# A change to a kernel

A Trainium2 kernel in raw Bass. Each change is traced through the code before it is run; then its result is given, and at the end why.

## The inputs

From the reference program:

~~~python
kernel_name = 'mk_flamingo_gated_d1_seqx_r4_4faa87'
~~~

The reference program's inputs, by name, type and shape:

~~~text
x: float32 [8, 512, 256]
ctx_1024: float32 [8, 512, 256]
g_xattn: float32 [1]
g_ffn: float32 [1]
L0_xattn_wq: float32 [256, 256]
L0_xattn_bq: float32 [256]
L0_xattn_wk: float32 [256, 256]
L0_xattn_bk: float32 [256]
L0_xattn_wv: float32 [256, 256]
L0_xattn_bv: float32 [256]
L0_xattn_wo: float32 [256, 256]
L0_xattn_bo: float32 [256]
L0_xattn_pos_bias: float32 [512, 512]
L0_xattn_gamma: float32 [256]
L0_xattn_beta: float32 [256]
L0_xattn_w1: float32 [256, 1024]
L0_xattn_b1: float32 [1024]
L0_xattn_w2: float32 [1024, 256]
L0_xattn_b2: float32 [256]
L0_ffn_W_r: float32 [256, 256]
L0_ffn_W_k: float32 [256, 256]
L0_ffn_W_v: float32 [256, 256]
L0_ffn_mu_r: float32 [256]
L0_ffn_mu_k: float32 [256]
~~~

## The kernel

This version passes the check below. Parts that the changes do not touch are left out, as marked.

~~~python
from contextlib import ExitStack
import concourse.bass as bass
from concourse import mybir
F32 = mybir.dt.float32
F32R = mybir.dt.float32r
ALU = mybir.AluOpType
ACT = mybir.ActivationFunctionType
AX_X = mybir.AxisListType.X
P = 128
BATCH = 8
T = 512
D = 256
# ... lines 13 to 15 left out
TT = T // P
DC = D // P
HC = H // P
NQ = HC // 2
PAIR = 1024
HD = 6
WIN = 2 * P
# ... lines 23 to 34 left out
def flamingo_gated_block(nc, A_x, A_ctx, A_vec, A_rows, A_far, A_pos, A_wk, A_wq, A_wv, A_wo,
                         A_w1, A_w2, A_fk, A_fr, A_fv, out):
    ctx = ExitStack()
    with ctx:
        def sb(name, cols, dt=F32):
            return ctx.enter_context(nc.sbuf_tensor(name, [P, cols], dt))[:, :]
        def sem(name):
            return ctx.enter_context(nc.semaphore(name))
# ... lines 43 to 58 left out
        ew_hi = sb("ew_hi", TT * WIN, F32R)
        ew_lo = sb("ew_lo", TT * WIN, F32R)
# ... lines 61 to 87 left out
        x_in = sb("x_in", TT * D)
# ... lines 89 to 92 left out
        xr_hi, xr_lo = hid_hi[0], hid_lo[0]
# ... lines 94 to 96 left out
        KINDS = ("head", "mid", "ff", "fin")
# ... lines 98 to 105 left out
        ps = ctx.enter_context(nc.psum_tensor("ps", [P, 4 * PAIR], F32))
        def bank(pair, b=0, n=512):
            o = pair * PAIR + 512 * b
            return ps[:, o:o + n]
# ... lines 110 to 132 left out
        norm_done = {k: sem(f"norm_{k}_done") for k in ("head", "mid", "fin")}
        emb_bo_done, ff_sum_done = sem("emb_bo_done"), sem("ff_sum_done")
        a_scaled_done, a_rows_done = sem("a_scaled_done"), sem("a_rows_done")
        emb_done, emb_turned, emb_hi_done, emb_lo_done = (sem("emb_done"), sem("emb_turned"), sem("emb_hi_done"),
                                                          sem("emb_lo_done"))
# ... lines 138 to 142 left out
        den_done, num_done, den_read, recip_done = sem("den_done"), sem("num_done"), sem("den_read"), sem("recip_done")
# ... lines 144 to 148 left out
        beta_w1_done, b1_done = sem("beta_w1_done"), sem("b1_done")
        w1_done, hid_shifted, neg_b1_done = sem("w1_done"), sem("hid_shifted"), sem("neg_b1_done")
        hid_hi_done, hid_lo_done, w2_done, ff_half_done = (sem("hid_hi_done"), sem("hid_lo_done"), sem("w2_done"),
                                                           sem("ff_half_done"))
        x_beta_done, scaled_done, x1_done = sem("x_beta_done"), sem("scaled_done"), sem("x1_done")
        fin_turned, xn_t_done, delta_done = sem("fin_turned"), sem("xn_t_done"), sem("delta_done")
        xk_done, xr_done = sem("xk_done"), sem("xr_done")
        xk_hi_done, xk_lo_done, xr_hi_done, xr_lo_done = (sem("xk_hi_done"), sem("xk_lo_done"), sem("xr_hi_done"),
                                                              sem("xr_lo_done"))
        fk_done, fr_done, fv_done = sem("fk_done"), sem("fr_done"), sem("fv_done")
# ... lines 159 to 165 stand in the diff
        def most(count, top):
            return min(count, top) if isinstance(count, int) else count
        def has(n):
            return not isinstance(n, int) or 0 <= n < BATCH
        def f32(ap):
            return ap.bitcast(F32)
        def tile(ap, a, n=D):
            return ap[:, a * n:(a + 1) * n]
        def low(eng, dst, src, hi, ready, count, done):
            eng.wait_ge(ready, count)
            eng.tensor_tensor(dst, src, f32(hi), ALU.subtract).then_inc(done, 1)
# ... lines 177 to 183 stand in the diff
        def y_low(eng, n):
            low(eng, y_lo, y, y_hi, y_hi_done, n + 1, y_lo_done)
        def sq_low(eng, n):
            low(eng, sq_lo, xk, sq_hi, sq_hi_done, n + 1, sq_lo_done)
        def make_emb(eng, n, p):
            eng.wait_ge(ctx_landed, 16 * (n + 1))
            eng.wait_ge(norm_done["head"], TT * (n + 1))
            eng.tensor_tensor(emb[p], x_in, emb[p], ALU.add).then_inc(emb_done, 1)
        def is_last(n):
            return isinstance(n, int) and n == BATCH - 1
        def delta_of(eng, n):
            after(eng, out_stored, 16 * n)
            for c in range(DC):
                o = c * (T + 1)
                eng.wait_ge(xn_t_done, DC * n + c + 1)
                eng.tensor_tensor(tile(out_sb, c, T), xn_t[:, o + 1:o + 1 + T], xn_t[:, o:o + T],
                                  ALU.subtract).then_inc(delta_done, 1)
        def hid_of(n, q):
            if is_last(n) and q >= 2:
                return (hid[q % 2],) + ((emb_hi, emb_lo) if q == 2 else (ek_hi, ek_lo))
            return hid[q % 2], hid_hi[q % 2], hid_lo[q % 2]
        def hid_free(eng, n, q):
            if is_last(n) and q >= 2:
                eng.wait_ge(*((v_done, BATCH) if q == 2 else (wo_done, BATCH)))
# ... lines 208 to 214 stand in the diff
            return half(ap, h)[:, D * c:D * (c + 1)]
        def xn_half(h, shift):
            return xn_t.rearrange("p (c t) -> p c t", c=DC)[:, :, 2 * P * h + shift:2 * P * (h + 1) + shift]
        last_delta_t, last_xk_t, last_xr_t, last_y = hid[0], hid[1], gate_q, y
        def x1_of(n):
            return emb[BATCH % 2] if is_last(n) else x1
        def run_steps(eng, step):
            for n in range(1, BATCH):
                step(n, n % 2)
        def ew_window(j):
# ... lines 225 to 247 left out
        def _(sp):
            def batch_dma(sb_tile, dram, n):
                return sb_tile.rearrange("p (b a d) -> p b a d", b=1, a=TT), rows_of(dram, n)
            def load_x(n):
                after(sp, emb_done, n)
                sp.dma_start(*batch_dma(x_in, A_x, n)).then_inc(x_landed, 16)
# ... lines 254 to 257 left out
            def load_again(n):
                after(sp, x1_done, TT * n)
# ... lines 260 to 283 left out
            def step(i, p):
                if has(i - 1):
                    load_again(i - 1)
                if has(i + 2):
                    load_x(i + 2)
                    load_ctx(i + 2, p)
                if has(i - 2):
# ... lines 291 to 294 left out
            for h in range(2):
                sp.wait_ge(out_done, BATCH + h)
                sp.dma_start(rows_of(out, BATCH - 1)[:, :, 2 * h:2 * h + 2],
                             half(last_y, h).rearrange("p (b a d) -> p b a d", b=1, a=2)).then_inc(out_stored, 16)
            sp.wait_ge(out_stored, 16 * (BATCH + 1))
        @block.gpsimd
        def _(pool):
            def stats(kind, n):
# ... lines 303 to 306 left out
                pool.tensor_tensor(nm[kind], mvs[:, 0], minus_one, ALU.mult).then_inc(ve_done[kind], 1)
                pool.wait_ge(ve_done[kind], 2 * (n + 1))
                if kind == "ff":
                    after(pool, x1_done, TT * n)
# ... lines 311 to 314 left out
                pool.tensor_tensor(nmr[kind], nm[kind], rs[kind], ALU.mult).then_inc(nmr_done[kind], 1)
# ... lines 316 to 321 left out
            def scale_a(n, p):
# ... lines 323 to 325 left out
                with_row(a_rows[p], norm, gamma_rows, ALU.mult, a_scaled_done)
# ... lines 327 to 329 left out
            def unit_low(u):
                pool.wait_ge(w_hi_done, u + 1)
                pool.tensor_tensor(w_lo[u], stage[UNIT_STAGE[u]], f32(w_hi[u]), ALU.subtract).then_inc(w_lo_done[u], 1)
# ... lines 333 to 350 left out
            stats("head", 0)
# ... lines 352 to 362 left out
            for a in range(TT):
                v = tile(far_in, TT + a, FAR)
                pool.tensor_scalar(v, v, c_col[:, a:a + 1], None, ALU.mult).then_inc(far_masked, 1)
            stats("head", 1)
# ... lines 367 to 369 left out
            low(pool, emb_lo, xk, emb_hi, emb_raw_done, 1, emb_lo_done)
# ... lines 371 to 375 left out
            stats("head", 2)
            make_emb(pool, 2, 0)
            pool.wait_ge(dve_const, 4)
            def step(i, p):
                a, b, d, e = i - 2, i - 1, i + 1, i + 2
                ev_low(i)
                if has(a):
# ... lines 383 to 385 left out
                if has(d):
                    emb_plus_bo(d, 1 - p)
                y_low(pool, i)
                if has(e):
                    stats("head", e)
                if has(a):
                    sq_low(pool, a)
# ... lines 393 to 396 left out
                if is_last(i):
                    finish_a(i, p)
                if has(e):
# ... lines 400 to 403 left out
            def last_stats(kind, h):
# ... lines 405 to 408 left out
                pool.tensor_tensor(ve[kind][:, cols], mvs[:, 1][:, cols], eps_col[:, cols], ALU.add).then_inc(ve_done[kind], 1)
                if kind == "fin":
                    pool.tensor_tensor(nm[kind][:, cols], mvs[:, 0][:, cols], minus_one[:, cols], ALU.mult
                                       ).then_inc(ve_done[kind], 1)
                pool.wait_ge(ve_done[kind], 2 * (BATCH - 1) + (h + 1) * (2 if kind == "fin" else 1))
                pool.wait_ge(*((norm_done["fin"], TT * (BATCH - 1)) if kind == "fin" else (x1_done, TT * (BATCH - 1))))
                pool.tensor_tensor(rs[kind][:, cols], ve[kind][:, cols], minus_half[:, cols], ALU.pow
                                   ).then_inc(rs_done[kind], 1)
                if kind == "fin":
# ... lines 418 to 440 stand in the diff
        def _(dve):
            def row_stats(kind, n, src, between=None):
                after(dve, mv_done[kind], TT * n)
                for a in range(TT):
                    dve.bn_stats(tile(st[kind], a, HD), tile(src, a)).then_inc(st_done[kind], 1)
                if between is not None:
                    between()
                dve.wait_ge(st_done[kind], TT * (n + 1))
                after(dve, ve_done[kind], 2 * n)
# ... lines 450 to 454 left out
            def head_stats(n):
                dve.wait_ge(x_landed, 16 * (n + 1))
                row_stats("head", n, x_in)
            def emb_low(n):
                dve.wait_ge(emb_hi_done, n + 1)
                dve.tensor_tensor(emb_lo, pair(0), f32(emb_hi), ALU.subtract).then_inc(emb_lo_done, 1)
            def key_max(n, src=1):
# ... lines 462 to 467 left out
                for c in range(DC):
                    bk = vec[:, C_BK + c:C_BK + c + 1]
                    dve.tensor_scalar(kbias[:, c:c + 1], neg_kmax[:, c:c + 1], bk, bk, ALU.subtract, ALU.add
# ... lines 471 to 495 left out
            def keys_low(n):
                dve.wait_ge(ek_hi_done, n + 1)
                dve.tensor_tensor(ek_lo, pair(0), f32(ek_hi), ALU.subtract).then_inc(ek_lo_done, 1)
            def weigh_values(n):
                dve.wait_ge(val_done, n + 1)
                dve.tensor_tensor(val, pair(0), val, ALU.mult).then_inc(ev_done, 1)
            def unit_low(u):
# ... lines 503 to 505 left out
                if u in W1_UNITS:
                    k = u - W1_UNITS[0]
                    dve.scalar_tensor_tensor(out=lo, in0=raw, scalar=vec[:, C_GAMMA + k:C_GAMMA + k + 1], in1=hi,
                                             op0=ALU.mult, op1=ALU.subtract).then_inc(w_lo_done[u], 1)
                else:
                    dve.tensor_tensor(lo, raw, hi, ALU.subtract).then_inc(w_lo_done[u], 1)
            def sums_low(n, part):
                dve.wait_ge(sums_hi_done, 2 * n + part + 1)
                r = sums_r[part]
                dve.tensor_tensor(r[64:FAR], bank(2, part, D)[64:FAR], f32(r)[64:FAR], ALU.subtract).then_inc(sums_lo_done, 1)
            def recip(n, c):
# ... lines 517 to 520 left out
                dve.scalar_tensor_tensor(out=tile(y, c, T), in0=tile(gate_q, c, T), scalar=1.0, in1=bank(1, c),
                                         op0=ALU.add, op1=ALU.mult).then_inc(den_read, 1)
                dve.wait_ge(den_read, DC * n + c + 1)
                dve.reciprocal(tile(y, c, T), tile(y, c, T)).then_inc(recip_done, 1)
            def make_y(n):
                for c in range(DC):
                    dve.wait_ge(num_done, DC * n + c + 1)
                    dve.wait_ge(recip_done, DC * n + c + 1)
                    dve.tensor_tensor(tile(y, c, T), bank(2, c), tile(y, c, T), ALU.mult).then_inc(y_done, 1)
            def scale_ff(n):
# ... lines 531 to 535 left out
                for a in range(TT):
                    dve.scalar_tensor_tensor(out=tile(x1_of(n), a), in0=tile(res, a), scalar=mv["ff"][:, 2 * a:2 * a + 1],
                                             in1=gamma_t, op0=ALU.subtract, op1=ALU.mult).then_inc(scaled_done, 1)
            def finish_x1(n):
                dve.wait_ge(rs_done["ff"], n + 1)
                dve.wait_ge(x_beta_done, n + 1)
                for a in range(TT):
                    dve.wait_ge(scaled_done, TT * n + a + 1)
                    dve.scalar_tensor_tensor(out=tile(x1_of(n), a), in0=tile(x1_of(n), a), scalar=rs["ff"][:, a:a + 1],
                                             in1=tile(x_beta, a), op0=ALU.mult, op1=ALU.add).then_inc(x1_done, 1)
            def ff_sum(n, p):
                after(dve, norm_done["mid"], most(TT * (n + 2), TT * BATCH))
                dve.wait_ge(a_rows_done, n + 1)
                for h in range(2):
                    dve.wait_ge(*((ff_half_done, n + 1) if h == 0 else (w2_done, NQ * (n + 1))))
# ... lines 551 to 555 left out
            def fin_stats(n):
                dve.wait_ge(x1_done, TT * (n + 1))
                row_stats("fin", n, x1_of(n))
            def normalise_tiles(kind, src, tiles):
                dst = x_in if kind == "head" else norm
                for a in tiles:
                    dve.tensor_scalar(tile(dst, a), tile(src, a), rs[kind][:, a:a + 1], nmr[kind][:, a:a + 1],
                                      ALU.mult, ALU.add).then_inc(norm_done[kind], 1)
# ... lines 564 to 567 left out
            def normalise_fin(n):
                dve.wait_ge(mid_turned, most(n + 2, BATCH))
                dve.wait_ge(a_scaled_done, most(n + 2, BATCH))
                dve.wait_ge(nmr_done["fin"], n + 1)
                normalise_tiles("fin", x1_of(n), range(FIN_DVE))
            def mixed(n, dst, mu, done, chunks):
                for c in chunks:
                    dve.wait_ge(delta_done, DC * n + c + 1)
                    dve.scalar_tensor_tensor(out=tile(dst, c, T), in0=tile(out_sb, c, T), scalar=vec[:, mu + c:mu + c + 1],
                                             in1=xn_t[:, c * (T + 1):c * (T + 1) + T], op0=ALU.mult, op1=ALU.add
# ... lines 578 to 580 left out
            def mix_r(n, chunks=range(DC)):
                mixed(n, xr, C_MUR, xr_done, chunks)
            def square(n):
                dve.wait_ge(relu_k_done, n + 1)
                dve.tensor_tensor(xk, xk, pair(0), ALU.mult).then_inc(sq_done, 1)
            def gate_ffn(n):
                dve.wait_ge(fv_done, n + 1)
                dve.wait_ge(tanh_r_done, n + 1)
                dve.scalar_tensor_tensor(out=out_sb, in0=xr, scalar=1.0, in1=pair(0), op0=ALU.add, op1=ALU.mult
                                         ).then_inc(gated_done, 1)
            def make_out(n):
                dve.wait_ge(gated_done, n + 1)
                dve.scalar_tensor_tensor(out=out_sb, in0=out_sb, scalar=gates[:, 1:2], in1=x1, op0=ALU.mult, op1=ALU.add
# ... lines 594 to 616 left out
            def a_low(n):
                dve.wait_ge(a_hi_done, DC * (n + 1))
                dve.tensor_tensor(a_lo, pair(2), f32(a_hi), ALU.subtract).then_inc(a_lo_done, 1)
            def make_b1():
# ... lines 621 to 623 left out
                dve.tensor_scalar(neg_b1, b1, -1.0, None, ALU.mult).then_inc(neg_b1_done, 1)
            def hidden_low(n, q):
                j = NQ * n + q
                shifted, _, lo = hid_of(n, q)
                hid_free(dve, n, q)
                for b in range(2):
                    m = 2 * q + b
                    dve.wait_ge(hid_shifted, 2 * j + b + 1)
                    dve.scalar_tensor_tensor(out=tile(lo, b, T), in0=bank(relu_pair(n, q), b), scalar=neg_b1[:, m:m + 1],
                                             in1=tile(shifted, b, T), op0=ALU.max, op1=ALU.subtract
                                             ).then_inc(hid_lo_done, 1)
# ... lines 635 to 638 left out
            dve.wait_ge(nmr_done["head"], 1)
            normalise_tiles("head", x_in, range(TT - FIRST_DVE, TT))
            dve.wait_ge(ctx_landed, 16)
            dve.wait_ge(norm_done["head"], TT)
            for h in range(2):
                v = tile(emb[0], h, 2 * D)
                dve.tensor_tensor(v, tile(x_in, h, 2 * D), v, ALU.add
# ... lines 646 to 657 left out
            for j in range(TT):
                dve.wait_ge(ew_hi_done, j // 2 * 2 + 2)
                dve.tensor_tensor(band(ew_lo, j), ew_window(j), f32(band(ew_hi, j)), ALU.subtract
# ... lines 661 to 663 left out
            dve.tensor_tensor(far_c[32:64], bank(1, 1)[32:64], f32(far_c)[32:64], ALU.subtract).then_inc(far_lo_done, 1)
# ... lines 665 to 667 left out
            unit_low(2)
            sums_low(0, 1)
            recip(0, 1)
            make_y(0)
            y_low(dve, 0)
            first_attention_sum()
            key_max(1)
            normalise_mid(0)
            make_b1()
            unit_low(3)
# ... lines 678 to 685 stand in the diff
            dve.wait_ge(dve_const, 2)
            dve.tensor_scalar(beta_t, beta_t, gates[:, 0:1], None, ALU.mult).then_inc(dve_const, 1)
            dve.tensor_scalar(gates[:, 1:2], gates[:, 2:3], 0.5, None, ALU.mult).then_inc(dve_const, 1)
            keys_low(1)
            weigh_values(1)
            hidden_low(0, 1)
            dve.wait_ge(dve_const, 4)
            def step(i, p):
                a, b, d, e = i - 2, i - 1, i + 1, i + 2
                sums_low(i, 0)
                recip(i, 0)
                sums_low(i, 1)
                if has(a):
                    mix_k(a)
                if has(d):
                    emb_low(d)
                recip(i, 1)
                if has(a):
                    mix_r(a)
                make_y(i)
                if has(a):
                    square(a)
                if has(d):
# ... lines 709 to 712 left out
                if has(e):
                    head_stats(e)
                hidden_low(b, 2)
                if has(d):
                    sum_keys(d)
                attention_sum(i, p)
                hidden_low(b, 3)
                if has(a):
                    gate_ffn(a)
                normalise_mid(i)
                if has(a):
# ... lines 724 to 729 left out
                hidden_low(i, 0)
                hidden_low(i, 1)
                normalise_fin(b)
                if has(d):
# ... lines 734 to 738 left out
            def last_sum(h):
# ... lines 740 to 742 left out
                dve.tensor_tensor(half(res, h), bank(3, h), half(a_rows[b % 2], h), ALU.add).then_inc(ff_sum_done, 1)
# ... lines 744 to 756 left out
            def last_fin_stats(h):
                dve.wait_ge(x1_done, TT * b + 2 * h + 2)
                last_row_stats("fin", h, x1_of(b))
            def last_scale(h):
                dve.wait_ge(mv_done["ff"], TT * (BATCH - 1) + 2 * h + 2)
                dve.wait_ge(res_done, b)
                for t in (2 * h, 2 * h + 1):
                    dve.scalar_tensor_tensor(out=tile(x1_of(b), t), in0=tile(res, t), scalar=mv["ff"][:, 2 * t:2 * t + 1],
                                             in1=gamma_t, op0=ALU.subtract, op1=ALU.mult).then_inc(scaled_done, 1)
            def last_finish(h):
                dve.wait_ge(rs_done["ff"], BATCH + h)
                dve.wait_ge(x_beta_done, BATCH)
                for t in (2 * h, 2 * h + 1):
                    dve.wait_ge(scaled_done, TT * b + t + 1)
                    dve.scalar_tensor_tensor(out=tile(x1_of(b), t), in0=tile(x1_of(b), t), scalar=rs["ff"][:, t:t + 1],
                                             in1=tile(x_beta, t), op0=ALU.mult, op1=ALU.add).then_inc(x1_done, 1)
            def last_normalise(h):
                dve.wait_ge(mid_turned, BATCH)
                dve.wait_ge(a_scaled_done, BATCH)
                dve.wait_ge(fin_turned, DC * b)
                dve.wait_ge(nmr_done["fin"], BATCH + h)
                t = 2 * h + 1
                dve.tensor_scalar(tile(norm, t), tile(x1_of(b), t), rs["fin"][:, t:t + 1], nmr["fin"][:, t:t + 1],
                                  ALU.mult, ALU.add).then_inc(last_norm_dve, 1)
            def last_difference(h):
                dve.wait_ge(xn_t_done, DC * (BATCH - 1) + h + 1)
                dve.wait_ge(hid_lo_done, 2 * NQ * BATCH)
                dve.tensor_tensor(half(last_delta_t, h).rearrange("p (c t) -> p c t", c=DC), xn_half(h, 1), xn_half(h, 0),
                                  ALU.subtract).then_inc(delta_done, 1)
            def last_mix(dst, mu, h, done):
                dve.wait_ge(delta_done, DC * (BATCH - 1) + h + 1)
                for c in range(DC):
                    dve.scalar_tensor_tensor(out=chunk(dst, h, c), in0=chunk(last_delta_t, h, c),
                                             scalar=vec[:, mu + c:mu + c + 1], in1=xn_half(h, 0)[:, c], op0=ALU.mult, op1=ALU.add
                                             ).then_inc(done, 1)
            def last_mix_k(h):
                last_mix(last_xk_t, C_MUK, h, xk_done)
            def last_mix_r(h):
                dve.wait_ge(den_read, DC * BATCH)
                last_mix(last_xr_t, C_MUR, h, xr_done)
            def last_xk_low(h):
# ... lines 798 to 803 stand in the diff
                dve.scalar_tensor_tensor(out=half(last_y, h), in0=half(last_y, h), scalar=1.0, in1=bank(3, h),
                                         op0=ALU.add, op1=ALU.mult).then_inc(gated_done, 1)
            def last_out(h):
                dve.wait_ge(gated_done, BATCH + h)
                dve.scalar_tensor_tensor(out=half(last_y, h), in0=half(last_y, h), scalar=gates[:, 1:2],
                                         in1=half(x1_of(b), h), op0=ALU.mult, op1=ALU.add).then_inc(out_done, 1)
            hidden_low(b, 2)
# ... lines 811 to 841 stand in the diff
            for h in range(2):
                last_gate(h)
                last_out(h)
        @block.scalar
        def _(act):
            def normalise_tile(kind, src, a):
                act.activation(tile(x_in if kind == "head" else norm, a), tile(src, a), ACT.Identity, bias=nmr[kind][:, a:a + 1],
                               scale=rs[kind][:, a:a + 1]).then_inc(norm_done[kind], 1)
            def normalise(kind, n, src):
                if kind == "head":
                    after(act, emb_done, n)
                elif kind == "mid":
                    after(act, fin_turned, DC * (n - 1))
                else:
                    act.wait_ge(mid_turned, most(n + 2, BATCH))
                    act.wait_ge(a_scaled_done, most(n + 2, BATCH))
                act.wait_ge(nmr_done[kind], n + 1)
                for a in range(FIN_DVE if kind == "fin" else 0, TT - FIRST_DVE if kind == "mid" else TT):
                    normalise_tile(kind, src, a)
# ... lines 861 to 877 left out
            def exp_q(n, src=1):
                act.wait_ge(q_done, n + 1)
                after(act, den_read, DC * n)
# ... lines 881 to 896 left out
            def turned_copy(n):
                after(act, xr_done, DC * n)
                for c in range(DC):
                    o = c * (T + 1) + 1
                    act.wait_ge(fin_turned, DC * n + c + 1)
                    act.activation(xn_t[:, o:o + T], bank(2, c), ACT.Copy).then_inc(xn_t_done, 1)
            def mixed_high(n):
                for c in range(DC):
                    act.wait_ge(xk_done, DC * n + c + 1)
# ... lines 906 to 913 stand in the diff
                act.wait_ge(xk_lo_done, n + 1)
                act.activation(xk, pair(0), ACT.Relu).then_inc(relu_k_done, 1)
            def tanh_r(n):
                act.wait_ge(fr_done, n + 1)
                act.activation(xr, pair(2), ACT.Tanh, scale=0.5).then_inc(tanh_r_done, 1)
            def square_high(n):
                act.wait_ge(sq_done, n + 1)
                act.wait_ge(num_done, most(DC * (n + 3), DC * BATCH))
                act.activation(sq_hi, xk, ACT.Copy).then_inc(sq_hi_done, 1)
# ... lines 923 to 925 left out
            def a_high(n):
                after(act, w1_done, NQ * n)
# ... lines 928 to 930 left out
            def hidden_high(n, q):
                j = NQ * n + q
# ... lines 933 to 954 left out
            act.wait_ge(nmr_done["head"], 1)
            for a in range(TT - FIRST_DVE):
                normalise_tile("head", x_in, a)
# ... lines 958 to 975 left out
            for j in range(TT):
                act.wait_ge(pos_turned, j // 2 + 1)
                act.activation(band(ew_hi, j), ew_window(j), ACT.Copy).then_inc(ew_hi_done, 1)
# ... lines 979 to 982 left out
            normalise("head", 1, x_in)
# ... lines 984 to 993 left out
            normalise("mid", 0, res)
# ... lines 995 to 998 left out
            normalise("head", 2, x_in)
# ... lines 1000 to 1003 left out
            def step(i, p):
                a, b, d, e = i - 2, i - 1, i + 1, i + 2
                if has(d):
# ... lines 1007 to 1011 left out
                    unit_high(7)
                if has(a):
                    mixed_high(a)
                    mixed_r_high(a)
                    relu_k(a)
                y_high(i)
                if has(a):
                    square_high(a)
                    tanh_r(a)
# ... lines 1021 to 1029 stand in the diff
                    exp_q(d)
                hidden_high(i, 0)
                hidden_high(i, 1)
                normalise("fin", b, x1)
                if has(d):
                    ek_high(d)
                if not is_last(i):
                    turned_copy(b)
                if has(d):
                    sums_high(d, 0)
# ... lines 1040 to 1042 left out
            def last_normalise(h):
                act.wait_ge(mid_turned, BATCH)
                act.wait_ge(a_scaled_done, BATCH)
                act.wait_ge(fin_turned, DC * b)
                act.wait_ge(nmr_done["fin"], BATCH + h)
                t = 2 * h
                act.activation(tile(norm, t), tile(x1_of(b), t), ACT.Identity, bias=nmr["fin"][:, t:t + 1],
                               scale=rs["fin"][:, t:t + 1]).then_inc(norm_done["fin"], 1)
# ... lines 1051 to 1054 left out
            def last_xk_high(h):
                act.wait_ge(fk_done, b)
                act.wait_ge(xk_done, DC * (b + h + 1))
                act.activation(half(xk_hi, h), half(last_xk_t, h), ACT.Copy).then_inc(xk_hi_done, 1)
            def last_xr_high(h):
                act.wait_ge(ff_half_done, BATCH + 1)
                act.wait_ge(xr_done, DC * (b + h + 1))
                act.activation(half(xr_hi, h), half(last_xr_t, h), ACT.Copy).then_inc(xr_hi_done, 1)
            def last_relu_k(h):
                act.wait_ge(fk_done, BATCH + h)
                act.wait_ge(xk_lo_done, BATCH + h)
# ... lines 1066 to 1072 stand in the diff
                act.wait_ge(fr_done, BATCH + h)
                act.activation(half(last_y, h), bank(2, h), ACT.Tanh, scale=0.5).then_inc(tanh_r_done, 1)
            hidden_high(b, 2)
            hidden_high(b, 3)
# ... lines 1077 to 1099 stand in the diff
                return pe.matmul(o, s, m, start=start, stop=stop, skip_group_check=True)
            def turn(dst, src, done, by_chunk=False):
                for c in range(DC):
                    for a in range(TT):
                        last = pe.transpose(bank(dst, c)[:, a * P:(a + 1) * P],
                                            src[:, D * a + c * P:D * a + (c + 1) * P], ident)
                    if by_chunk or c == DC - 1:
                        last.then_inc(done, 1)
            def turn_back(dst, src, done):
                for a in range(TT):
# ... lines 1110 to 1163 left out
            def relus_read(count):
                after(pe, hid_lo_done, 2 * count)
# ... lines 1166 to 1169 left out
            def keys(n, dst=1):
                pe.wait_ge(emb_hi_done, n + 1)
                if dst == 1:
                    after(pe, den_read, DC * n)
                channels_out(dst, unit(0, 0), emb_hi, emb_lo, emb_lo_done, n + 1, k_done)
            def queries(n, dst=1, keys_in=1):
                if keys_in != 1:
                    pe.wait_ge(den_read, DC * n)
                elif dst == 1:
                    pe.wait_ge(ek_done, DC * (n + 1))
                    relus_read(NQ * (n - 1))
                channels_out(dst, unit(0, 1), emb_hi, emb_lo, emb_lo_done, n + 1, q_done)
            def values(n, dst=1, between=None):
                if dst == 1:
                    pe.wait_ge(exp_q_done, DC * (n + 1))
                rows_out(dst, unit(1, 0), emb_hi, emb_lo, emb_lo_done, n + 1, v_done, None, between, between is not None)
            def turn_keys(n):
                pe.wait_ge(emb_lo_done, n + 1)
                relus_read(NQ * (n - 1) + 1)
# ... lines 1189 to 1195 left out
            def weigh(n, part, dst, hi, lo, lo_ready, done, between=None, ahead=None):
                near(dst, 0, hi, (ew_hi, ew_lo), True)
                if part == 0:
                    pe.wait_ge(lo_ready, n + 1)
                    near(dst, 0, lo, (ew_hi,))
                    after(pe, xn_t_done, DC * (n - 1))
                    relus_read(NQ * (n - 1) + 2)
# ... lines 1203 to 1215 left out
                if part == 1:
                    near(dst, 0, lo, (ew_hi,))
# ... lines 1218 to 1220 left out
                near(dst, 1, hi, (ew_hi, ew_lo), True)
                near(dst, 1, lo, (ew_hi,))
# ... lines 1223 to 1226 left out
            def weigh_first():
# ... lines 1228 to 1233 left out
                for c in range(DC):
                    near(1, c, ek_hi, (ew_hi, ew_lo), True)
# ... lines 1236 to 1238 left out
                    near(1, c, ek_lo, (ew_hi,))
# ... lines 1240 to 1246 left out
            def channels_and_beta(dst, w, m, done):
# ... lines 1248 to 1256 left out
                pe.wait_ge(emb_lo_done, 2)
# ... lines 1258 to 1262 left out
            def hidden(n, q, hi_count=None):
                for k in range(DC):
                    if hi_count is not None:
                        pe.wait_ge(a_hi_done, hi_count + k + 1)
                    for b in range(2):
                        m = 2 * q + b
                        for w in (w_hi, w_lo):
                            mm(bank(relu_pair(n, q), b), w[2 + k][:, m * P:(m + 1) * P], tile(a_hi, k, T), k == 0 and w is w_hi, False)
                pe.wait_ge(a_lo_done, n + 1)
                for b in range(2):
                    m = 2 * q + b
                    for k in range(DC):
                        last = mm(bank(relu_pair(n, q), b), w_hi[2 + k][:, m * P:(m + 1) * P], tile(a_lo, k, T), False, k == DC - 1)
                last.then_inc(w1_done, 1)
            def add_hidden(n, q):
                _, hi, lo = hid_of(n, q)
                def add(part, act_part, a, last_part):
                    for b in range(2):
                        m = 2 * q + b
                        s = act_part[:, T * b + a * P:T * b + (a + 1) * P]
                        for w in part:
                            o = mm(tile(pair(3), a), s, tile(w[4 + m // 4], m % 4),
                                   q == 0 and a % 2 == 0 and b == 0 and part is hi_lo and w is w_hi,
                                   last_part and q == NQ - 1 and a % 2 == 1 and b == 1)
                    return o
                hi_lo, hi_only = (w_hi, w_lo), (w_hi,)
                if q == 0:
                    after(pe, ff_sum_done, DC * n)
                pe.wait_ge(hid_hi_done, 2 * (NQ * n + q + 1))
                for a in range(TT):
                    add(hi_lo, hi, a, False)
                pe.wait_ge(hid_lo_done, 2 * (NQ * n + q + 1))
                for a in range(TT):
                    last = add(hi_only, lo, a, True)
                    if q == NQ - 1 and a == TT // 2 - 1:
                        last.then_inc(ff_half_done, 1)
                last.then_inc(w2_done, 1)
            def turn_fin(n):
                pe.wait_ge(norm_done["fin"], TT * (n + 1))
                relus_read(most(NQ * (n + 1) + 2, NQ * BATCH))
                turn(2, norm, fin_turned, by_chunk=True)
            def ffn_k(n):
                pe.wait_ge(emb_lo_done, most(n + 4, BATCH))
                channels_out(0, unit(6, 0), xk_hi, xk_lo, xk_lo_done, n + 1, fk_done, xk_hi_done, DC * n)
            def ffn_r(n):
                pe.wait_ge(y_done, most(DC * (n + 3), DC * BATCH))
                pe.wait_ge(xn_t_done, DC * (n + 1))
                pe.wait_ge(xr_hi_done, n + 1)
                hi, lo = xr_split(n)
                rows_out(2, unit(6, 1), hi, lo, xr_lo_done, n + 1, fr_done)
            def ffn_v(n, before_low=None):
                pe.wait_ge(sq_hi_done, n + 1)
                relus_read(most(NQ * (n + 1) + 3, NQ * BATCH))
                rows_out(0, unit(7, 0), sq_hi, sq_lo, sq_lo_done, n + 1, fv_done, before_low=before_low)
            def identity_products(count):
                for _ in range(count):
                    mm(bank(3, 1)[:, 0:P], ident, ident, True, True)
            pe.wait_ge(ident_set, 2)
            identity_products(25)
            for h in range(2):
                pe.wait_ge(*((emb_half_done, 1) if h == 0 else (emb_done, 1)))
                for c in range(DC):
                    for a in range(2 * h, 2 * h + 2):
                        last = pe.transpose(bank(0, c)[:, a * P:(a + 1) * P],
                                            emb[0][:, D * a + c * P:D * a + (c + 1) * P], ident)
            last.then_inc(emb_turned, 1)
# ... lines 1329 to 1363 left out
            pe.wait_ge(den_read, DC)
            for k in range(DC):
                pe.wait_ge(unit_landed[W1_UNITS[k]], unit_count(W1_UNITS[k]))
            channels_and_beta(1, unit(0, 0), 0, k_done)
            pe.wait_ge(y_hi_done, 1)
            rows_out(2, unit(1, 1), y_hi, y_lo, y_lo_done, 1, wo_done, wo_half_done)
            channels_and_beta(0, unit(0, 1), DC * DC, q_done)
            pe.wait_ge(norm_done["mid"], TT)
            turn(2, norm, mid_turned)
            pe.wait_ge(b1_done, 1)
            for u in W1_UNITS:
                pe.wait_ge(w_lo_done[u], 1)
# ... lines 1376 to 1383 stand in the diff
            pe.wait_ge(val_done, 2)
            add_hidden(0, 0)
            pe.wait_ge(w_lo_done[5], 1)
            def step(i, p):
                a, b, d = i - 2, i - 1, i + 1
                pe.wait_ge(ek_hi_done, i + 1)
                pe.wait_ge(val_done, i + 1)
                weigh(i, 0, 1, ek_hi, ek_lo, ek_lo_done, den_done)
                if has(d):
                    turn_emb(d, 1 - p)
                pe.wait_ge(ev_hi_done, i + 1)
                pe.wait_ge(sums_lo_done, 2 * i + 1)
                weigh(i, 1, 2, ev_hi, ev_lo, ev_lo_done, num_done, lambda: add_hidden(b, 1))
                if has(a):
                    if a == 0:
                        for u in (6, 7):
                            pe.wait_ge(w_lo_done[u], 1)
# ... lines 1401 to 1411 stand in the diff
                rows_out(2, unit(1, 1), y_hi, y_lo, y_lo_done, i + 1, wo_done)
                pe.wait_ge(ek_done, most(DC * (b + 3), DC * BATCH))
                pe.wait_ge(den_read, most(DC * (b + 2), DC * BATCH))
                hidden(b, 3)
# ... lines 1416 to 1424 stand in the diff
                    pe.wait_ge(gated_done, a + 1)
                relus_read(NQ * i - 1)
                hidden(i, 0, DC * i)
                hidden(i, 1)
                if has(d):
                    values(d)
                    turn_keys(d)
                if not is_last(i):
                    add_hidden(i, 0)
                    turn_fin(b)
            run_steps(pe, step)
            a, b = BATCH - 2, BATCH - 1
            def add_last(q, h):
                _, hi, lo = hid_of(b, q)
                tiles = (2 * h, 2 * h + 1)
                pe.wait_ge(hid_hi_done, 2 * (NQ * b + q + 1))
# ... lines 1441 to 1446 left out
                pe.wait_ge(hid_lo_done, 2 * (NQ * b + q + 1))
                for t in tiles:
                    for c in range(2):
                        m = 2 * q + c
                        last = mm(tile(pair(3), t), lo[:, T * c + t * P:T * c + (t + 1) * P], tile(w_hi[4 + m // 4], m % 4),
                                  False, q == NQ - 1 and t % 2 == 1 and c == 1)
                if q == NQ - 1:
                    last.then_inc(ff_half_done, 1)
            def last_turn(h):
                pe.wait_ge(norm_done["fin"], TT * b + h + 1)
                pe.wait_ge(last_norm_dve, h + 1)
# ... lines 1458 to 1490 left out
            def last_gates(h):
                pe.wait_ge(tanh_r_done, a + 1)
                pe.wait_ge(xr_hi_done, BATCH + h)
                last_rows(bank(2, h), unit(6, 1), xr_hi, xr_lo, h, xr_lo_done, BATCH + h, fr_done)
            def last_values(h):
                pe.wait_ge(sq_hi_done, BATCH + h)
                last_rows(bank(3, h), unit(7, 0), sq_hi, sq_lo, h, *((sq_lo_done, BATCH) if h == 0 else (last_sq_lo, 1)), fv_done)
            def turn_and_first_keys():
                last_turn(1)
                last_keys(0)
            pe.wait_ge(den_read, DC * BATCH)
            relus_read(NQ * b)
# ... lines 1503 to 1513 stand in the diff
            pe.wait_ge(sq_done, a + 1)
            ffn_v(a, turn_and_first_keys)
            last_gates(0)
            last_keys(1)
            last_gates(1)
            last_values(0)
            last_values(1)
_SHAPE = (BATCH, T, D)
def kernel(x, ctx_1024, g_xattn, g_ffn, L0_xattn_wq, L0_xattn_bq, L0_xattn_wk, L0_xattn_bk, L0_xattn_wv, L0_xattn_bv,
# ... lines 1523 to 1555 left out
~~~

## The check

Each version is built for the chip and then run in the instruction-level simulator with its race detector on. The run must end, and the outputs must be finite and agree with the reference within bounds. A version can fail by a data race, a semaphore race, a deadlock, NaN or inf, wrong values, a read of memory that it has not written, or a refusal by the build. The simulator fills memory that was never written with NaN and refuses most reads of bytes that still belong to an earlier tile.

## Change 1, to the kernel above

~~~diff
--- before.py
+++ after.py
@@ -159,7 +159,7 @@
         relu_k_done, sq_done, sq_hi_done, sq_lo_done, tanh_r_done = (sem("relu_k_done"), sem("sq_done"), sem("sq_hi_done"),
                                                                    sem("sq_lo_done"), sem("tanh_r_done"))
         gated_done, out_done = sem("gated_done"), sem("out_done")
-        last_norm_dve, last_sq, last_sq_lo = sem("last_norm_dve"), sem("last_sq"), sem("last_sq_lo")
+        last_norm_dve, last_sq_lo = sem("last_norm_dve"), sem("last_sq_lo")
         def after(eng, s, count):
             if not isinstance(count, int) or count > 0:
                 eng.wait_ge(s, count)
@@ -177,7 +177,7 @@
         def xk_low(eng, n):
             low(eng, xk_lo, xk, xk_hi, xk_hi_done, DC * (n + 1), xk_lo_done)
         def xr_split(n):
-            return (ew_hi, ew_lo) if isinstance(n, int) and n == BATCH - 2 else (xr_hi, xr_lo)
+            return (ew_hi, ew_lo) if isinstance(n, int) and n in (BATCH - 3, BATCH - 2) else (xr_hi, xr_lo)
         def xr_low(eng, n):
             hi, lo = xr_split(n)
             low(eng, lo, xr, hi, xr_hi_done, n + 1, xr_lo_done)
@@ -208,7 +208,9 @@
             else:
                 after(eng, w2_done, NQ * n + q - 1)
         def relu_pair(n, q):
-            return (0, 2, 1, 0)[q] if is_last(n) else (0, 2, 0, 1)[q]
+            if is_last(n):
+                return (0, 2, 1, 0)[q]
+            return (0, 2, 1, 0)[q] if isinstance(n, int) and n == BATCH - 2 else (0, 2, 0, 1)[q]
         def half(ap, h):
             return ap[:, PAIR // 2 * h:PAIR // 2 * (h + 1)]
         def chunk(ap, h, c):
@@ -418,23 +420,15 @@
                     pool.wait_ge(rs_done[kind], BATCH + h)
                     pool.tensor_tensor(nmr[kind][:, cols], nm[kind][:, cols], rs[kind][:, cols], ALU.mult
                                        ).then_inc(nmr_done["fin"], 1)
-            def last_xr_low(h):
-                pool.wait_ge(xr_hi_done, BATCH + h)
-                pool.tensor_tensor(half(xr_lo, h), half(last_xr_t, h), f32(half(xr_hi, h)), ALU.subtract
-                                   ).then_inc(xr_lo_done, 1)
             a, b = BATCH - 2, BATCH - 1
             x_plus_beta(b)
             xk_low(pool, a)
             last_stats("ff", 0)
+            pool.wait_ge(x1_done, TT * b + 2)
             xr_low(pool, a)
             last_stats("fin", 0)
             last_stats("ff", 1)
             last_stats("fin", 1)
-            sq_low(pool, a)
-            last_xr_low(0)
-            pool.wait_ge(relu_k_done, BATCH)
-            pool.tensor_tensor(half(last_xk_t, 0), half(last_xk_t, 0), half(last_xk_t, 0), ALU.mult).then_inc(sq_done, 1)
-            last_xr_low(1)
             pool.wait_ge(sq_hi_done, BATCH)
             pool.tensor_tensor(half(sq_lo, 0), half(last_xk_t, 0), f32(half(sq_hi, 0)), ALU.subtract).then_inc(sq_lo_done, 1)
         @block.vector
@@ -678,8 +672,8 @@
             a_low(0)
             sum_keys(1)
             head_stats(2)
+            hidden_low(0, 0)
             keep_values(1, 3)
-            hidden_low(0, 0)
             dve.wait_ge(act_const, 3)
             dve.tensor_tensor(bias_rows, bias_rows, beta_t, ALU.add).then_inc(dve_const, 1)
             dve.tensor_scalar(gamma_t, gamma_t, gates[:, 0:1], None, ALU.mult).then_inc(dve_const, 1)
@@ -798,6 +792,13 @@
                 dve.wait_ge(xk_hi_done, DC * (BATCH - 1) + h + 1)
                 dve.tensor_tensor(half(xk_lo, h), half(last_xk_t, h), f32(half(xk_hi, h)), ALU.subtract
                                   ).then_inc(xk_lo_done, 1)
+            def last_xr_low(h):
+                dve.wait_ge(xr_hi_done, BATCH + h)
+                dve.tensor_tensor(half(xr_lo, h), half(last_xr_t, h), f32(half(xr_hi, h)), ALU.subtract
+                                  ).then_inc(xr_lo_done, 1)
+            def last_square(h):
+                dve.wait_ge(relu_k_done, BATCH + h)
+                dve.tensor_tensor(half(last_xk_t, h), half(last_xk_t, h), bank(1, h), ALU.mult).then_inc(sq_done, 1)
             def last_gate(h):
                 dve.wait_ge(fv_done, BATCH + h)
                 dve.wait_ge(tanh_r_done, BATCH + h)
@@ -811,31 +812,34 @@
             hidden_low(b, 3)
             delta_of(dve, a)
             mix_k(a)
+            mix_r(a)
             last_sum(0)
             last_ff_stats(0)
             last_scale(0)
-            mix_r(a)
             last_finish(0)
             last_fin_stats(0)
             last_sum(1)
             last_ff_stats(1)
             last_scale(1)
             last_normalise(0)
+            last_finish(1)
             square(a)
-            last_finish(1)
             last_fin_stats(1)
             last_difference(0)
+            last_normalise(1)
             last_mix_k(0)
-            last_normalise(1)
+            sq_low(dve, a)
             last_xk_low(0)
             last_mix_r(0)
             last_difference(1)
             last_mix_k(1)
+            last_xr_low(0)
+            last_xk_low(1)
             last_mix_r(1)
-            last_xk_low(1)
+            last_square(0)
+            last_xr_low(1)
             gate_ffn(a)
-            dve.wait_ge(relu_k_done, BATCH + 1)
-            dve.tensor_tensor(half(last_xk_t, 1), half(last_xk_t, 1), bank(1, 1), ALU.mult).then_inc(last_sq, 1)
+            last_square(1)
             make_out(a)
             dve.wait_ge(sq_hi_done, BATCH + 1)
             dve.tensor_tensor(half(sq_lo, 1), half(last_xk_t, 1), f32(half(sq_hi, 1)), ALU.subtract).then_inc(last_sq_lo, 1)
@@ -906,8 +910,9 @@
                     act.activation(tile(xk_hi, c, T), tile(xk, c, T), ACT.Copy).then_inc(xk_hi_done, 1)
             def mixed_r_high(n):
                 act.wait_ge(xr_done, DC * (n + 1))
-                if isinstance(n, int) and n == BATCH - 2:
+                if isinstance(n, int) and n in (BATCH - 3, BATCH - 2):
                     act.wait_ge(num_done, DC * BATCH)
+                    act.wait_ge(fr_done, BATCH - 3 if n == BATCH - 3 else BATCH - 2)
                 act.activation(xr_split(n)[0], xr, ACT.Copy).then_inc(xr_hi_done, 1)
             def relu_k(n):
                 act.wait_ge(fk_done, n + 1)
@@ -1021,9 +1026,11 @@
                 if has(d):
                     exp_keys(d)
                 hidden_high(b, 2)
-                if has(e):
+                if has(e) and i > 1:
                     normalise("head", e, x_in)
                 hidden_high(b, 3)
+                if i == 1:
+                    normalise("head", e, x_in)
                 normalise("mid", i, res)
                 a_high(i)
                 if has(d):
@@ -1066,7 +1073,7 @@
                 act.activation(half(last_xk_t, h), bank(1, h), ACT.Relu).then_inc(relu_k_done, 1)
             def last_square_high(h):
                 act.wait_ge(fv_done, b)
-                act.wait_ge(*((sq_done, BATCH) if h == 0 else (last_sq, 1)))
+                act.wait_ge(sq_done, BATCH + h)
                 act.activation(half(sq_hi, h), half(last_xk_t, h), ACT.Copy).then_inc(sq_hi_done, 1)
             def last_tanh_r(h):
                 act.wait_ge(y_lo_done, BATCH)
@@ -1077,23 +1084,23 @@
             turned_copy(a)
             mixed_high(a)
             mixed_r_high(a)
+            relu_k(a)
             last_normalise(0)
-            relu_k(a)
             square_high(a)
             last_turned_copy(0)
             tanh_r(a)
+            last_normalise(1)
             last_xk_high(0)
-            last_normalise(1)
             last_turned_copy(1)
             last_xr_high(0)
             last_relu_k(0)
             last_xk_high(1)
-            last_square_high(0)
             last_tanh_r(0)
             last_xr_high(1)
+            last_square_high(0)
             last_relu_k(1)
+            last_tanh_r(1)
             last_square_high(1)
-            last_tanh_r(1)
         @block.tensor
         def _(pe):
             def mm(o, s, m, start, stop):
@@ -1376,8 +1383,8 @@
             def first_hidden():
                 pe.wait_ge(exp_q_done, DC * 2)
                 hidden(0, 0, 0)
+                hidden(0, 1)
             values(1, 3, first_hidden)
-            hidden(0, 1)
             pe.wait_ge(ek_done, DC * 2)
             turn_keys(1)
             pe.wait_ge(w_lo_done[4], 1)
@@ -1401,11 +1408,15 @@
                     ffn_k(a)
                 if has(d):
                     keys(d)
+                if is_last(i):
+                    pe.wait_ge(den_read, DC * BATCH)
+                    hidden(b, 2)
                 if has(a):
                     ffn_r(a)
                     pe.wait_ge(sq_done, a + 1)
-                pe.wait_ge(emb_lo_done, most(b + 3, BATCH))
-                hidden(b, 2)
+                if not is_last(i):
+                    pe.wait_ge(emb_lo_done, b + 3)
+                    hidden(b, 2)
                 if has(a):
                     pe.wait_ge(tanh_r_done, a + 1)
                 pe.wait_ge(y_hi_done, i + 1)
@@ -1416,9 +1427,12 @@
                 if has(a):
                     ffn_v(a)
                 add_hidden(b, 2)
-                add_hidden(b, 3)
+                if not is_last(i):
+                    add_hidden(b, 3)
                 pe.wait_ge(norm_done["mid"], TT * (i + 1))
                 turn(2, norm, mid_turned)
+                if is_last(i):
+                    add_hidden(b, 3)
                 if has(d):
                     queries(d)
                 if has(a):
@@ -1503,11 +1517,12 @@
             hidden(b, 2)
             relus_read(NQ * b + 1)
             hidden(b, 3)
-            turn_fin(a)
             pe.wait_ge(ff_sum_done, DC * b)
             for h in range(2):
                 for q in range(NQ):
                     add_last(q, h)
+                    if h == 0 and q == 0:
+                        turn_fin(a)
             ffn_k(a)
             ffn_r(a)
             last_turn(0)
~~~

### Trace

1. The hunks, in order.
- The `last_sq` semaphore goes.
- `xr_split` sends n=5 as well as n=6 to `ew_hi`/`ew_lo`.
- `relu_pair(6, q)` becomes (0,2,1,0) instead of (0,2,0,1), in PSUM pairs.
- Pool tail: `last_xr_low`, `sq_low(a)` and the first square leave, and a wait `x1_done >= TT*b+2` comes in.
- DVE prologue: `hidden_low(0,0)` moves before `keep_values(1,3)`.
- DVE tail: `last_xr_low` and `last_square` are added, and the order changes (`mix_r`, `last_finish`, `square`, `sq_low`).
- ACT: `mixed_r_high` waits on `num_done` and `fr_done` for n=5 and 6; `normalise("head")` is later in step 1; the tail is reordered and all squares use `sq_done`.
- PE prologue: `hidden(0,1)` moves inside `values(1,3,...)`.
- PE step 7: `hidden(6,2)` moves before `ffn_r(5)`, and `add_hidden(6,3)` after the mid turn.
- PE tail: `turn_fin(6)` moves after `add_last(0,0)`.

2. `xr_split` for n=5. `xr_hi, xr_lo = hid_hi[0], hid_lo[0]`, so the old choice shared bytes with the hidden splits of even q. In step 7, a=5. ACT waits `num_done >= 16`, which PE reaches after `weigh(7,1,...)`, the last printed reader of `ew_hi`/`ew_lo` as window weights. PE does not need `xr_hi_done` before that, so no cycle forms. For n=6 the wait is `fr_done >= 6`, so `ffn_r(5)` has finished reading `ew`. Pool's `xr_low(6)` waits `xr_hi_done >= 7`, which follows it. The buffers are 4*256=1024 columns, as wide as `xr`. This closes on the new `fr_done` wait.

3. `relu_pair(6,2)=1`. Does pair 1 still hold unread data when `hidden(6,2)` writes it? In step 7 `weigh(7,0,1,...)` puts the denominators there. `recip` reads `bank(1, c)` with `.then_inc(den_read, 1)`, and PE now waits `den_read >= 16` first. `keys(8)` is not issued. Its readers are ACT `hidden_high(6,2)` and DVE `hidden_low(6,2)`, which use `relu_pair`. Pair 1 closes.

4. `relu_pair(6,3)=0`. What else uses pair 0 around `hidden(6,3)`? `ffn_k(5)` wrote it, and `square(5)` reads `pair(0)`; PE has waited `sq_done >= 6` before `hidden(6,3)`, so the write itself is safe. `hidden(b, 3)` is old line 1415, and the hunk starting at old 1416 shows directly after it:
`if has(a): ffn_v(a)`.
`ffn_v(5)` is `rows_out(0, unit(7, 0), ...)`: it writes pair 0.

5. Does `ffn_v(5)` wait for the reads of `hidden(6,3)`? Its guard is `relus_read(most(NQ * (n + 1) + 3, NQ * BATCH))`. HC's value is left out, but `relu_pair` has four entries and q runs to 3, so NQ=4. With n=5 the count is 27, so the wait is `hid_lo_done >= 54`. `hidden_low` increments twice per j, with j = 4n+q. j=24, 25, 26 are (6,0), (6,1), (6,2); (6,3) is j=27 and needs 56. The count 27 fitted the old table, where (6,2) was in pair 0 and (6,3) in pair 1. With the new table it leaves (6,3) unguarded.

6. Might another wait in `ffn_v(5)` give the order? `sq_hi_done >= 6` comes from ACT `square_high(5)`, which precedes `hidden_high(6,3)` in the ACT step. `sq_lo_done >= 6` comes from Pool `sq_low(5)`, which waits only on `sq_hi_done`. Neither depends on reading `hidden(6,3)`. DVE runs `hidden_low(6,2)`, `attention_sum(7)`, `hidden_low(6,3)`, and PE is held only for the first of these. The body of `rows_out` is left out, but its printed arguments name only the sq semaphores, `fv_done` and `before_low=None`. The first wait that covers (6,3) is `add_hidden(6,3)`, with `hid_lo_done >= 56`, after `ffn_v(5)` on PE.

7. Consequence. TensorE can write pair 0 while ACT and DVE still have to read `bank(relu_pair(6,3), b)`. The Trainium skill's PSUM page says that any two of these engines on one bank and quadrant at once collide, with no stall. Even without overlap in time, nothing orders the overwrite after the reads. PE starts `ffn_v(5)` straight behind `hidden(6,3)`, whereas ACT and DVE cannot start reading before `w1_done` for (6,3), so the exposure is present in ordinary timing.

8. Could step 7 stop earlier? `add_hidden(6,3)` now follows the mid turn. That turn needs `norm_done["mid"] >= 32`, from ACT after `hidden_high(6,3)` and DVE after `hidden_low(6,3)` and `gate_ffn(5)`. Those need `w1_done` and `fv_done`, both produced by PE before the turn. `hid_free` for (6,3) needs `w2_done >= 26`, from `add_hidden(6,1)` inside `weigh`. `hidden(7,1)`'s splits need `w2_done >= 28`, issued before `hidden(7,0)`. No cycle.

9. Prologue. `hidden(0,1)` writes pair 2; `hidden(0,0)` ahead of it has waited `a_lo_done >= 1`, from `a_low(0)`, the last reader of the turned mid. `values(1,3,...)` is in pair 3, untouched. `hidden_low(0,0)` waits only for `hid_shifted`, and its matmuls are issued inside `values`, so DVE is served. The ACT lines around it are left out. In step 1, head batch 3 is merely normalised later. Nothing printed fails.

10. Tail. `turn_fin(6)` waits `relus_read(30)`, which covers (7,1) in pair 2; its pair 2 turn does not touch the pair 3 accumulation. DVE `delta_of(6)` waits for `turned_copy(6)`, fed by that turn, while `last_sum(0)` comes later on DVE, so PE is not held by it. `sq_low(6)` waits on `square_high(6)`, fed by the earlier `square(6)`. `last_xr_low(1)` waits for ACT `last_xr_high(1)`, behind `last_tanh_r(0)`, fed by `last_gates(0)`; its low half came from the earlier `last_xr_low(0)`. `last_square(h)` reads one PSUM operand, legal for VectorE. Both squares are now on DVE, so `sq_done` 8 and 9 come from one queue in order, and `BATCH + h` matches. No cycle or semaphore mix appears.

11. Weighing. Every other place closes. The missing order in steps 4 to 6 is reached in step 7 of the main loop, before the tail, and exists on every schedule: writing pair 0 in `ffn_v(5)` against the ACT and DVE reads of `hidden(6,3)`. Wrong values could follow, but the race detector should report the unordered PSUM access first. The forecast is a data race on PSUM pair 0.

Verdict before the run: it fails with a data race (chance of passing: 5 in 100).

### Result

The version failed with a data race.

~~~text
PsumBankConflict: PSUM bank conflict (core 0): Activation READ(ps) and the earlier PE WRITE(ps) both use PSUM bank 0, partitions 0-31, and nothing orders them: the earlier instruction is PE instruction #2678 and engine Activation is only synchronized with PE instructions through #2658.
Prior Instruction I-6137 :  PE Matmult out=[dt.float32@ps_set+256:[[4096, 128], [1, 256]]] in=[dt.float32r@w_hi7_set+256:[[512, 128], [1, 256]], dt.float32r@ev_lo_set+640:[[1024, 128], [1, 128]]] start_tensor_calc=False stop_tensor_calc=True tile_size=(128, 128) tile_position=(0, 0) 
Current Instruction I-2871 : ACT Activation wait:S[w2_done]>=26 out=[dt.float32r@hid_hi1_set:[[1024, 128], [1, 512]]] in=[dt.float32@ps_set:[[4096, 128], [1, 512]], dt.float32@b1_set+6:[[8, 128], [1, 1]], 1, 0] func=ActivationFunctionType.Relu  update:S[hid_hi_done]++1
~~~

## Trying a fix

Steps 4 to 6 found it. PE #2678 multiplies `w_hi7` by `ev_lo` in `ffn_v(5)`; the Activation read with `b1_set+6` is `hidden_high(6,3)`, synchronized only through PE #2658. The guard must count (6,3): 28, hence `hid_lo_done >= 56`.

~~~diff
--- before.py
+++ after.py
@@ -1320,5 +1320,5 @@
             def ffn_v(n, before_low=None):
                 pe.wait_ge(sq_hi_done, n + 1)
-                relus_read(most(NQ * (n + 1) + 3, NQ * BATCH))
+                relus_read(most(NQ * (n + 1) + (4 if n == BATCH - 3 else 3), NQ * BATCH))
                 rows_out(0, unit(7, 0), sq_hi, sq_lo, sq_lo_done, n + 1, fv_done, before_low=before_low)
             def identity_products(count):
~~~

The wait for 56 holds `ffn_v(5)` until DVE has read (6,3), and DVE reads it behind ACT through `hid_shifted`. Those reads need `hidden(6,3)` and `wo_done`, both earlier on PE, so no cycle shows. `hidden(7,0)` keeps count 27 but follows this wait. `ffn_v(6)` follows `add_last`, which already waits for 64. The risk is a dependency in the left-out `attention_sum`, or a tail fault that this one hid; both seem small. Chance of passing: 87 in 100.

The patched version passed the check.

The patched version passed the check, including the tail order, which no run tested alone; it was not run on a chip. The patch cures the fault and gives up the overlap of `ffn_v(5)` with the reads of (6,3); what PE issues behind `ffn_v(5)` waits with it. The reads of (6,3) also need `w2_done >= 26`, as the message shows; it comes from `add_hidden(6,1)`, which is earlier on PE too. That they need `wo_done` rests on the left-out body of `attention_sum`, since `hid_free` waits for it only at n=7. That DVE reads behind ACT through `hid_shifted` rests on an increment that is left out; the passing run bears it out, since the reported read is on ACT and the patch adds only a wait on `hid_lo_done`. `relus_read(NQ * i - 1)` at i=7 and the count 31 in `ffn_v(6)` are also one short for pair 0, though earlier waits cover them; both could be mended.

## Why change 1 failed

The deciding rule is that two engines on one PSUM bank and quadrant need an order between them. The message applies it, and the Trainium skill's PSUM page states it: the chip neither arbitrates nor stalls, so an overlap raises an error or gives wrong reads, and an early overwrite destroys the hidden values. Before the change (6,3) lay in pair 1 and (6,2) in pair 0, so the count 27 protected these lines.

On a chip the failing version would be exposed (not run).

The trace in hindsight. The forecast was right. Step 5 decided it with the count 27, and step 6 found no printed wait of `ffn_v(5)` that closes the gap. One sentence of step 6 is false: the first PE wait that covers (6,3) is not the one in `add_hidden(6,3)`. The wait `norm_done["mid"] >= 32` of the mid turn now comes before it, and as step 8 says it follows `hidden_high(6,3)` on ACT and `hidden_low(6,3)` on DVE. Both waits stand after `ffn_v(5)`, so the forecast does not change. Step 5 inferred NQ = 4 because H is left out; the `w2_done>=26` in the message agrees with it. Step 6 rested on the unseen body of `rows_out`, and the result settles that nothing in it orders the ACT read. Step 9 left the hidden ACT lines of the prologue open; the patched version shares them, so the check accepts them.

To carry over. When a table that assigns PSUM banks to hidden chunks is changed, recompute every count-based wait ahead of each later writer of those banks, since a count such as `NQ * (n + 1) + 3` encodes which chunk was the last to use the bank.
